# A change to a kernel

A Trainium2 kernel in raw Bass. Each change is traced through the code before it is run; then its result is given, and at the end why.

## The reference

~~~python
import numpy as np
import jax
import jax.numpy as jnp
def _softmax(x, axis=-1):
    return jax.nn.softmax(x, axis=axis)
def _gelu(x):
    return jax.nn.gelu(x, approximate=True)
def _silu(x):
    return jax.nn.silu(x)
def _sigmoid(x):
    return jax.nn.sigmoid(x)
def _layernorm(x, axis=-1, eps=1e-05):
    m = jnp.mean(x, axis=axis, keepdims=True)
    v = jnp.var(x, axis=axis, keepdims=True)
    return (x - m) / jnp.sqrt(v + eps)
def _scatter_add(tgt, idx, src, axis=0):
    return tgt.at[idx].add(src)
def _segment_sum(src, seg, n):
    return jax.ops.segment_sum(src, seg, n)
kernel_name = 'mk_rec_standalone_d1_rec_r8_3430cf'
def setup_inputs(seed: int=0):
    np.random.seed(seed)
    _w = jnp.asarray
    def _rec_inputs():
        import jax
        import jax.numpy as jnp
        _rk = jax.random.key(seed)
        r_state = -0.000928989 + 1.00043 * jax.random.normal(jax.random.fold_in(_rk, 1), (1024, 256), jnp.float32)
        r_token = jax.random.randint(jax.random.fold_in(_rk, 2), (1024,), 49, 31986, jnp.int32)
        return (r_state, r_token)
    r_state, r_token = _rec_inputs()
    def _L0_rec_setup():
        import jax, jax.numpy as jnp
        import numpy as np
        VOCAB = 4000
        HIDDEN = 256
        NLAYERS = 6
        BATCH = 512
        key = jax.random.key(seed)
        k1, k2, k3, k4 = jax.random.split(key, 4)
        state = jax.random.normal(k1, (BATCH, HIDDEN), dtype=jnp.float32)
        token = jax.random.randint(k2, (BATCH,), 0, VOCAB, dtype=jnp.int32)
        ih = jax.random.normal(k3, (NLAYERS, VOCAB, HIDDEN), dtype=jnp.float32) * 0.02
        hh = jax.random.normal(k4, (NLAYERS, HIDDEN, HIDDEN), dtype=jnp.float32) * 0.02
        return {'state': state, 'token': token, 'ih': ih, 'hh': hh}
    _L0_rec_all = _L0_rec_setup()
    _L0_rec_in = {k: v for k, v in _L0_rec_all.items() if k in ('ih', 'hh')}
    del _L0_rec_all
    return {'r_state': r_state, 'r_token': r_token, 'L0_rec_ih': _L0_rec_in['ih'], 'L0_rec_hh': _L0_rec_in['hh']}
def reference(r_state, r_token, L0_rec_ih, L0_rec_hh):
    import jax
    import jax.numpy as jnp
    def _L0_rec_ref(state, token, ih, hh):
        import jax, jax.numpy as jnp
        import numpy as np
        VOCAB = 4000
        HIDDEN = 256
        NLAYERS = 6
        BATCH = 512
        n_layers = ih.shape[0]
        for i in range(n_layers):
            gate = ih[i][token]
            state = jnp.tanh(state + jnp.matmul(state, hh[i]) * gate)
        return state
    y = _L0_rec_ref(r_state, r_token, L0_rec_ih, L0_rec_hh)
    return y
_drawn_inputs = setup_inputs
def setup_inputs(seed=0):
    import zlib
    import numpy as np
    out = dict(_drawn_inputs(seed))
    spreads = {}
    factors = {'L0_rec_ih': 3.854, 'L0_rec_hh': 3.835}
    for name, (base, spread) in spreads.items():
        noise = np.random.default_rng([zlib.crc32(name.encode()), seed]).standard_normal(out[name].shape)
        drawn = base * np.exp(spread * noise) if base else spread * noise
        out[name] = jnp.asarray(drawn.astype(out[name].dtype))
    for name, factor in factors.items():
        out[name] = (out[name] * factor).astype(out[name].dtype)
    return out
~~~

## The kernel

This version passes the check below.

~~~python
import concourse.bass as bass
from concourse import mybir
from contextlib import ExitStack
P = 128
BATCH = 1024
HIDDEN = 256
LAYERS = 6
VOCAB = 4000
KC = HIDDEN // P
QUARTERS = 4
LAST_QUARTER = QUARTERS - 1
QB = BATCH // QUARTERS
TILES = BATCH // P
TPQ = TILES // QUARTERS
PART_LAYERS = [4, 2]
PARTS = len(PART_LAYERS)
FIRST_LAYER = [sum(PART_LAYERS[:h]) for h in range(PARTS)]
STEPS = LAYERS * QUARTERS
LAST_LAYER = STEPS - QUARTERS
WARM_UP = 18
FIRST_SPLIT = QUARTERS
WEIGHTS_AFTER = {2: (0, 2), 3: (0, 6), 4: (1, 0), 5: (1, 2)}
DVE_LOW_STATE = [0, 1, 2, 3]
POOL_LOW_STATE = list(range(4, LAST_LAYER))
ORDER = [0, 1, 2, 4, 3] + list(range(5, STEPS))
AT = {n: k for k, n in enumerate(ORDER)}
GATHER_BEHIND = [5, 7, 9, 11, 13]
def recurrent_cells(nc, state_t, token, gate_rows, hh, out_t):
    f32, f32r = mybir.dt.float32, mybir.dt.float32r
    i32, u32 = mybir.dt.int32, mybir.dt.uint32
    ALU, ACT = mybir.AluOpType, mybir.ActivationFunctionType
    state_v = state_t.rearrange("(c p) (q b) -> q p c b", p=P, q=QUARTERS)
    out_v = out_t.rearrange("(c p) (q b) -> q p c b", p=P, q=QUARTERS)
    out_tile = out_t.rearrange("(c p) (t b) -> t p c b", p=P, t=TILES)
    w_v = hh.rearrange("l (c p) n -> l p c n", p=P)
    with ExitStack() as ctx:
        def sb(name, shape, dt):
            return ctx.enter_context(nc.sbuf_tensor(name, shape, dt))
        def sem(name):
            return ctx.enter_context(nc.semaphore(name))
        tok = sb("tok", [P, TILES], i32)
        tok_held = sb("tok_held", [P, TILES], f32)
        wrap = sb("wrap", [P, TILES], f32)
        row_of = sb("row_of", [P, TILES], i32)
        gate = [sb(f"gate{h}", [P, TILES, PART_LAYERS[h] * HIDDEN], f32) for h in range(PARTS)]
        w = sb("w", [P, LAYERS, KC, HIDDEN], f32)
        wr = sb("wr", [P, LAYERS, KC, 2, HIDDEN], f32r)
        s = sb("s", [P, QUARTERS, KC, QB], f32)
        sh = sb("sh", [P, QUARTERS, KC, QB], f32r)
        sl = sb("sl", [P, QUARTERS, KC, QB], f32r)
        pre = sb("pre", [P, QUARTERS, KC, QB], f32)
        gp = sb("gp", [P, QUARTERS, TPQ, HIDDEN], f32)
        ident = sb("ident", [P, P], f32)
        prod = [ctx.enter_context(nc.psum_tensor(f"prod{q}", [P, TPQ, HIDDEN], f32)) for q in range(QUARTERS)]
        turned = [ctx.enter_context(nc.psum_tensor(f"turned{q}", [P, KC, QB], f32)) for q in range(QUARTERS)]
        last_prod = [prod[LAST_QUARTER], prod[0]]
        last_turned = [turned[LAST_QUARTER], turned[0]]
        tok_in = sem("tok_in")
        state_in = [sem(f"state_in{q}") for q in range(QUARTERS)]
        w_in = [sem(f"w_in{l}") for l in range(LAYERS)]
        gate_in = [[sem(f"gate_in{h}_{t}") for t in range(TILES)] for h in range(PARTS)]
        ident_zero = sem("ident_zero")
        ident_ready = sem("ident_ready")
        index_step = sem("index_step")
        rows_ready = sem("rows_ready")
        wh_ready = sem("wh_ready")
        wl_ready = sem("wl_ready")
        sh_ready = sem("sh_ready")
        sl_dve = sem("sl_dve")
        sl_pool = sem("sl_pool")
        prod_ready = sem("prod_ready")
        gated = sem("gated")
        turn_ready = sem("turn_ready")
        pre_ready = sem("pre_ready")
        s_ready = sem("s_ready")
        out_done = sem("out_done")
        def wait_sh(eng, n):
            eng.wait_ge(sh_ready, AT[n - QUARTERS] + 1)
        def wait_sl(eng, n):
            made = n - QUARTERS
            if made in DVE_LOW_STATE:
                eng.wait_ge(sl_dve, DVE_LOW_STATE.index(made) + 1)
            else:
                eng.wait_ge(sl_pool, POOL_LOW_STATE.index(made) + 1)
        with nc.Block() as block:
            @block.sync
            def _(sp):
                def load_state(q):
                    sp.dma_start(s[:, q], state_v[q]).then_inc(state_in[q], 16)
                def load_weights(l):
                    sp.dma_start(w[:, l], w_v[l]).then_inc(w_in[l], 16)
                sp.dma_start(tok[:, :], token).then_inc(tok_in, 16)
                load_state(0)
                load_weights(0)
                load_state(1)
                sp.wait_ge(rows_ready, 1)
                load_state(2)
                load_weights(1)
                load_state(3)
                for l, (h, t) in WEIGHTS_AFTER.items():
                    sp.wait_ge(gate_in[h][t], 16)
                    load_weights(l)
                for q in range(QUARTERS - 1):
                    sp.wait_ge(s_ready, AT[LAST_LAYER + q] + 1)
                    sp.dma_start(out_v[q], s[:, q]).then_inc(out_done, 16)
                for t in range(TPQ):
                    sp.wait_ge(s_ready, STEPS + t)
                    sp.dma_start(out_tile[LAST_QUARTER * TPQ + t],
                                 s[:, LAST_QUARTER, :, t * P:(t + 1) * P]).then_inc(out_done, 16)
                sp.wait_ge(out_done, 16 * (QUARTERS - 1 + TPQ))
            @block.gpsimd
            def _(pool):
                nc.gpsimd.memset(ident[:, :], 0.0).then_inc(ident_zero, 1)
                pool.wait_ge(ident_zero, 1)
                nc.gpsimd.affine_select(out=ident[:, :], in_=ident[:, :], compare_op=ALU.not_equal, fill=1.0,
                                        base=0, pattern=[[-1, P]], channel_multiplier=1).then_inc(ident_ready, 1)
                def gather(h, t):
                    nc.gpsimd.indirect_dma_start(
                        gate[h][:, t], None, gate_rows[h],
                        bass.IndirectOffsetOnAxis(row_of[:, t:t + 1].bitcast(u32), 0),
                    ).then_inc(gate_in[h][t], 16)
                def low_state(n):
                    q = n % QUARTERS
                    pool.wait_ge(s_ready, AT[n] + 1)
                    nc.gpsimd.tensor_tensor(sl[:, q], s[:, q], sh[:, q].bitcast(f32), ALU.subtract).then_inc(sl_pool, 1)
                pool.wait_ge(rows_ready, 1)
                for t in range(TILES):
                    gather(0, t)
                for t in range(3):
                    gather(1, t)
                for n in POOL_LOW_STATE:
                    low_state(n)
                    if n in GATHER_BEHIND:
                        gather(1, 3 + GATHER_BEHIND.index(n))
            @block.scalar
            def _(act):
                def round_weights(l):
                    act.wait_ge(w_in[l], 16)
                    nc.scalar.copy(wr[:, l, :, 0], w[:, l]).then_inc(wh_ready, 1)
                def tanh(n):
                    q = n % QUARTERS
                    act.wait_ge(pre_ready, AT[n] + 1)
                    if n < LAST_LAYER:
                        nc.scalar.activation(sh[:, q], pre[:, q], ACT.Tanh).then_inc(sh_ready, 1)
                    nc.scalar.activation(s[:, q], pre[:, q], ACT.Tanh).then_inc(s_ready, 1)
                round_weights(1)
                for n in ORDER[:-1]:
                    tanh(n)
                    if n in (1, 5, 9, 13):
                        round_weights((n + 7) // QUARTERS)
                q = LAST_QUARTER
                for t in range(TPQ):
                    act.wait_ge(pre_ready, STEPS + t)
                    at = slice(t * P, (t + 1) * P)
                    nc.scalar.activation(s[:, q, :, at], pre[:, q, :, at], ACT.Tanh).then_inc(s_ready, 1)
            @block.vector
            def _(dve):
                dve.wait_ge(tok_in, 16)
                nc.vector.tensor_scalar(tok_held[:, :], tok[:, :], -float(VOCAB), float(VOCAB - 1), ALU.max, ALU.min).then_inc(index_step, 1)
                dve.wait_ge(index_step, 1)
                nc.vector.tensor_scalar(wrap[:, :], tok_held[:, :], 0.0, float(VOCAB), ALU.is_lt, ALU.mult).then_inc(index_step, 1)
                dve.wait_ge(index_step, 2)
                nc.vector.tensor_tensor(row_of[:, :], tok_held[:, :], wrap[:, :], ALU.add).then_inc(rows_ready, 1)
                def low_weights(l):
                    dve.wait_ge(wh_ready, l)
                    nc.vector.tensor_tensor(wr[:, l, :, 1], w[:, l], wr[:, l, :, 0].bitcast(f32), ALU.subtract).then_inc(wl_ready, 1)
                def low_state(n):
                    q = n % QUARTERS
                    dve.wait_ge(s_ready, AT[n] + 1)
                    nc.vector.tensor_tensor(sl[:, q], s[:, q], sh[:, q].bitcast(f32), ALU.subtract).then_inc(sl_dve, 1)
                def gates_of(n, t):
                    l, q = divmod(n, QUARTERS)
                    h = max(h for h in range(PARTS) if FIRST_LAYER[h] <= l)
                    at = (l - FIRST_LAYER[h]) * HIDDEN
                    return h, gate[h][:, q * TPQ + t[0]:q * TPQ + t[-1] + 1, at:at + HIDDEN]
                def gating(n):
                    q = n % QUARTERS
                    h, gates = gates_of(n, range(TPQ))
                    dve.wait_ge(prod_ready, AT[n] + 1)
                    for t in range(TPQ):
                        dve.wait_ge(gate_in[h][q * TPQ + t], 16)
                    nc.vector.tensor_tensor(gp[:, q], prod[q][:, :, :], gates, ALU.mult).then_inc(gated, 1)
                def sum_up(n):
                    q = n % QUARTERS
                    dve.wait_ge(turn_ready, AT[n] + 1)
                    nc.vector.tensor_tensor(pre[:, q], turned[q][:, :, :], s[:, q], ALU.add).then_inc(pre_ready, 1)
                gating(0)
                low_weights(1)
                sum_up(0)
                gating(1)
                low_state(0)
                sum_up(1)
                gating(2)
                gating(4)
                sum_up(2)
                low_state(1)
                low_weights(2)
                gating(3)
                sum_up(4)
                low_state(2)
                gating(5)
                sum_up(3)
                sum_up(5)
                low_state(3)
                gating(6)
                for n in range(7, STEPS - 1):
                    gating(n)
                    if n in (9, 13, 17):
                        low_weights((n + 3) // QUARTERS)
                    sum_up(n - 1)
                q, n = LAST_QUARTER, STEPS - 1
                for t in range(TPQ):
                    h, gates = gates_of(n, [t])
                    dve.wait_ge(prod_ready, STEPS + t)
                    nc.vector.tensor_tensor(gp[:, q, t:t + 1], last_prod[t][:, t:t + 1, :], gates, ALU.mult).then_inc(gated, 1)
                    if t == 0:
                        sum_up(n - 1)
                for t in range(TPQ):
                    at = slice(t * P, (t + 1) * P)
                    dve.wait_ge(turn_ready, STEPS + t)
                    nc.vector.tensor_tensor(pre[:, q, :, at], last_turned[t][:, :, at], s[:, q, :, at], ALU.add).then_inc(pre_ready, 1)
            @block.tensor
            def _(pe):
                def plain(n):
                    l, q = divmod(n, QUARTERS)
                    pe.wait_ge(w_in[l], 16)
                    pe.wait_ge(state_in[q], 16)
                    for t in range(TPQ):
                        for c in range(KC):
                            last = nc.tensor.matmul(prod[q][:, t, :], s[:, q, c, t * P:(t + 1) * P], w[:, l, c, :],
                                                    start=c == 0, stop=c == KC - 1)
                    last.then_inc(prod_ready, 1)
                def high(n, tiles, banks):
                    l, q = divmod(n, QUARTERS)
                    pe.wait_ge(wl_ready, l)
                    wait_sh(pe, n)
                    for half in range(2):
                        for t in tiles:
                            for c in range(KC):
                                nc.tensor.matmul(banks[t][:, t, :], sh[:, q, c, t * P:(t + 1) * P], wr[:, l, c, half],
                                                 start=half == 0 and c == 0 and t == tiles[0], stop=False,
                                                 skip_group_check=True)
                def low(n, tiles, banks):
                    l, q = divmod(n, QUARTERS)
                    wait_sl(pe, n)
                    for t in tiles:
                        for c in range(KC):
                            last = nc.tensor.matmul(banks[t][:, t, :], sl[:, q, c, t * P:(t + 1) * P], wr[:, l, c, 0],
                                                    start=False, stop=c == KC - 1, skip_group_check=True)
                    last.then_inc(prod_ready, 1)
                def turns(n, tiles, banks):
                    q = n % QUARTERS
                    for t in tiles:
                        for c in range(KC):
                            last = nc.tensor.transpose(banks[t][:, c, t * P:(t + 1) * P],
                                                       gp[:, q, t, c * P:(c + 1) * P], ident[:, :])
                    last.then_inc(turn_ready, 1)
                def turn(n):
                    pe.wait_ge(gated, AT[n] + 1)
                    turns(n, range(TPQ), [turned[n % QUARTERS]] * TPQ)
                def product(n):
                    high(n, range(TPQ), [prod[n % QUARTERS]] * TPQ)
                    low(n, range(TPQ), [prod[n % QUARTERS]] * TPQ)
                pe.wait_ge(ident_ready, 1)
                for _ in range(WARM_UP):
                    nc.tensor.transpose(turned[0][:, 0, 0:P], ident[:, :], ident[:, :])
                plain(0)
                plain(1)
                turn(0)
                plain(2)
                high(4, range(TPQ), [prod[0]] * TPQ)
                turn(1)
                low(4, range(TPQ), [prod[0]] * TPQ)
                plain(3)
                turn(2)
                turn(4)
                product(5)
                turn(3)
                high(6, range(TPQ), [prod[2]] * TPQ)
                turn(5)
                low(6, range(TPQ), [prod[2]] * TPQ)
                for n in range(7, STEPS - 1):
                    product(n)
                    turn(n - 1)
                n, q = STEPS - 1, LAST_QUARTER
                for t in range(TPQ):
                    if t == 1:
                        pe.wait_ge(gated, AT[LAST_LAYER] + 1)
                    high(n, [t], last_prod)
                    low(n, [t], last_prod)
                    if t == 0:
                        turn(n - 1)
                for t in range(TPQ):
                    pe.wait_ge(gated, STEPS + t)
                    if t == 1:
                        pe.wait_ge(pre_ready, AT[LAST_LAYER] + 1)
                    turns(n, [t], last_turned)
def kernel(r_state, r_token, L0_rec_ih, L0_rec_hh):
    import numpy as _np
    import concourse.bacc as _bacc
    from concourse import mybir as _mybir
    from concourse.bass_utils import run_bass_kernel_spmd as _run
    ih = _np.asarray(L0_rec_ih).transpose(1, 0, 2)
    arrays = {
        "state_t": _np.ascontiguousarray(_np.asarray(r_state).T),
        "token": _np.ascontiguousarray(_np.asarray(r_token).reshape(TILES, P).T),
        "hh": _np.ascontiguousarray(_np.asarray(L0_rec_hh)),
    }
    for h, l in enumerate(FIRST_LAYER):
        arrays[f"gates{h}"] = _np.ascontiguousarray(ih[:, l:l + PART_LAYERS[h]]).reshape(VOCAB, -1)
    nc = _bacc.Bacc("TRN2", target_bir_lowering=False, num_devices=1)
    dram = {n: nc.dram_tensor(f"{n}_dram", a.shape, _mybir.dt.from_np(a.dtype), kind="ExternalInput").ap() for n, a in arrays.items()}
    out_t = nc.dram_tensor("out_t_dram", (HIDDEN, BATCH), _mybir.dt.float32, kind="ExternalOutput").ap()
    recurrent_cells(nc, dram["state_t"], dram["token"], [dram[f"gates{h}"] for h in range(PARTS)], dram["hh"], out_t)
    r = _run(nc, [{f"{n}_dram": a for n, a in arrays.items()}], core_ids=[0])
    return _np.ascontiguousarray(r.results[0]["out_t_dram"].T)
~~~

## The check

Each version is built for the chip and then run in the instruction-level simulator with its race detector on. The run must end, and the outputs must be finite and agree with the reference within bounds. A version can fail by a data race, a semaphore race, a deadlock, NaN or inf, wrong values, a read of memory that it has not written, or a refusal by the build. The simulator fills memory that was never written with NaN and refuses most reads of bytes that still belong to an earlier tile.

## Change 1, to the kernel above

~~~diff
--- before.py
+++ after.py
@@ -12,23 +12,26 @@
 QB = BATCH // QUARTERS
 TILES = BATCH // P
 TPQ = TILES // QUARTERS
-PART_LAYERS = [4, 2]
+PART_LAYERS = [6]
 PARTS = len(PART_LAYERS)
 FIRST_LAYER = [sum(PART_LAYERS[:h]) for h in range(PARTS)]
 STEPS = LAYERS * QUARTERS
 LAST_LAYER = STEPS - QUARTERS
-WARM_UP = 18
-FIRST_SPLIT = QUARTERS
-WEIGHTS_AFTER = {2: (0, 2), 3: (0, 6), 4: (1, 0), 5: (1, 2)}
+WARM_UP = 8
+PIECES = [(0, 2), (2, 2), (4, 1), (5, 1)]
+DVE_FILLS = [(0, 0, 1), (2, 0, 2), (0, 1, 1), (0, 2, 2), (2, 2, 2), (0, 4, 2), (2, 4, 2)]
+ACT_FILLS = [(1, 0, 1), (3, 0, 2), (1, 1, 1), (1, 2, 2), (3, 2, 2), (1, 4, 2), (3, 4, 2)]
+DMA_FILLS = [6, 7]
 DVE_LOW_STATE = [0, 1, 2, 3]
-POOL_LOW_STATE = list(range(4, LAST_LAYER))
-ORDER = [0, 1, 2, 4, 3] + list(range(5, STEPS))
-AT = {n: k for k, n in enumerate(ORDER)}
-GATHER_BEHIND = [5, 7, 9, 11, 13]
+POOL_LOW_STATE = [4, 5, 6, 8, 7] + list(range(9, LAST_LAYER))
+DVE_LOW_WEIGHTS = [1, 2]
+POOL_LOW_WEIGHTS = {5: 3, 9: 4, 13: 5}
+ROUND_BEHIND = {0: 2, 4: 3, 8: 4, 12: 5}
 def recurrent_cells(nc, state_t, token, gate_rows, hh, out_t):
     f32, f32r = mybir.dt.float32, mybir.dt.float32r
     i32, u32 = mybir.dt.int32, mybir.dt.uint32
     ALU, ACT = mybir.AluOpType, mybir.ActivationFunctionType
+    table = gate_rows[0]
     state_v = state_t.rearrange("(c p) (q b) -> q p c b", p=P, q=QUARTERS)
     out_v = out_t.rearrange("(c p) (q b) -> q p c b", p=P, q=QUARTERS)
     out_tile = out_t.rearrange("(c p) (t b) -> t p c b", p=P, t=TILES)
@@ -38,11 +41,15 @@
             return ctx.enter_context(nc.sbuf_tensor(name, shape, dt))
         def sem(name):
             return ctx.enter_context(nc.semaphore(name))
+        def quarter_sems(name):
+            return [sem(f"{name}{q}") for q in range(QUARTERS)]
         tok = sb("tok", [P, TILES], i32)
         tok_held = sb("tok_held", [P, TILES], f32)
         wrap = sb("wrap", [P, TILES], f32)
         row_of = sb("row_of", [P, TILES], i32)
-        gate = [sb(f"gate{h}", [P, TILES, PART_LAYERS[h] * HIDDEN], f32) for h in range(PARTS)]
+        last_row = sb("last_row", [1, LAYERS * HIDDEN], f32)
+        ones = sb("ones", [1, P], f32)
+        gate = sb("gate", [P, TILES, LAYERS * HIDDEN], f32)
         w = sb("w", [P, LAYERS, KC, HIDDEN], f32)
         wr = sb("wr", [P, LAYERS, KC, 2, HIDDEN], f32r)
         s = sb("s", [P, QUARTERS, KC, QB], f32)
@@ -53,35 +60,48 @@
         ident = sb("ident", [P, P], f32)
         prod = [ctx.enter_context(nc.psum_tensor(f"prod{q}", [P, TPQ, HIDDEN], f32)) for q in range(QUARTERS)]
         turned = [ctx.enter_context(nc.psum_tensor(f"turned{q}", [P, KC, QB], f32)) for q in range(QUARTERS)]
+        spread = [bank.rearrange("p c b -> p (c b)")[:, 0:count * HIDDEN]
+                  for bank, (_, count) in zip([turned[1], turned[2], turned[3], prod[3]], PIECES)]
         last_prod = [prod[LAST_QUARTER], prod[0]]
         last_turned = [turned[LAST_QUARTER], turned[0]]
         tok_in = sem("tok_in")
-        state_in = [sem(f"state_in{q}") for q in range(QUARTERS)]
+        row_in = sem("row_in")
+        state_in = quarter_sems("state_in")
         w_in = [sem(f"w_in{l}") for l in range(LAYERS)]
-        gate_in = [[sem(f"gate_in{h}_{t}") for t in range(TILES)] for h in range(PARTS)]
+        gate_in = [sem(f"gate_in{t}") for t in range(TILES)]
+        fill_in = {t: sem(f"fill_in{t}") for t in DMA_FILLS}
         ident_zero = sem("ident_zero")
         ident_ready = sem("ident_ready")
+        ones_ready = sem("ones_ready")
         index_step = sem("index_step")
         rows_ready = sem("rows_ready")
+        spread_ready = sem("spread_ready")
+        filled_dve = sem("filled_dve")
+        filled_act = sem("filled_act")
         wh_ready = sem("wh_ready")
-        wl_ready = sem("wl_ready")
-        sh_ready = sem("sh_ready")
-        sl_dve = sem("sl_dve")
-        sl_pool = sem("sl_pool")
-        prod_ready = sem("prod_ready")
-        gated = sem("gated")
-        turn_ready = sem("turn_ready")
-        pre_ready = sem("pre_ready")
-        s_ready = sem("s_ready")
+        wl_dve = sem("wl_dve")
+        wl_pool = sem("wl_pool")
+        prod_ready = quarter_sems("prod_ready")
+        gated = quarter_sems("gated")
+        turn_ready = quarter_sems("turn_ready")
+        pre_ready = quarter_sems("pre_ready")
+        sh_ready = quarter_sems("sh_ready")
+        s_ready = quarter_sems("s_ready")
+        sl_dve = quarter_sems("sl_dve")
+        sl_pool = quarter_sems("sl_pool")
+        end_prod = sem("end_prod")
+        end_gated = sem("end_gated")
+        end_turn = sem("end_turn")
+        end_pre = sem("end_pre")
+        end_s = sem("end_s")
         out_done = sem("out_done")
-        def wait_sh(eng, n):
-            eng.wait_ge(sh_ready, AT[n - QUARTERS] + 1)
-        def wait_sl(eng, n):
-            made = n - QUARTERS
-            if made in DVE_LOW_STATE:
-                eng.wait_ge(sl_dve, DVE_LOW_STATE.index(made) + 1)
-            else:
-                eng.wait_ge(sl_pool, POOL_LOW_STATE.index(made) + 1)
+        def done(n):
+            return n // QUARTERS + 1
+        def columns(i):
+            first, count = PIECES[i]
+            return slice(first * HIDDEN, (first + count) * HIDDEN)
+        def fills_of(t, fills):
+            return max(i + 1 for i, (_, first, count) in enumerate(fills) if first <= t < first + count)
         with nc.Block() as block:
             @block.sync
             def _(sp):
@@ -90,21 +110,21 @@
                 def load_weights(l):
                     sp.dma_start(w[:, l], w_v[l]).then_inc(w_in[l], 16)
                 sp.dma_start(tok[:, :], token).then_inc(tok_in, 16)
-                load_state(0)
-                load_weights(0)
-                load_state(1)
-                sp.wait_ge(rows_ready, 1)
-                load_state(2)
+                for q in range(QUARTERS):
+                    load_state(q)
                 load_weights(1)
-                load_state(3)
-                for l, (h, t) in WEIGHTS_AFTER.items():
-                    sp.wait_ge(gate_in[h][t], 16)
+                for t in DMA_FILLS:
+                    sp.dma_start(gate[:, t], table[VOCAB - 1:VOCAB, :].to_broadcast([P, LAYERS * HIDDEN])).then_inc(fill_in[t], 16)
+                for l in range(2, LAYERS):
                     load_weights(l)
                 for q in range(QUARTERS - 1):
-                    sp.wait_ge(s_ready, AT[LAST_LAYER + q] + 1)
+                    sp.wait_ge(s_ready[q], LAYERS)
                     sp.dma_start(out_v[q], s[:, q]).then_inc(out_done, 16)
                 for t in range(TPQ):
-                    sp.wait_ge(s_ready, STEPS + t)
+                    if t == 0:
+                        sp.wait_ge(s_ready[LAST_QUARTER], LAYERS)
+                    else:
+                        sp.wait_ge(end_s, t)
                     sp.dma_start(out_tile[LAST_QUARTER * TPQ + t],
                                  s[:, LAST_QUARTER, :, t * P:(t + 1) * P]).then_inc(out_done, 16)
                 sp.wait_ge(out_done, 16 * (QUARTERS - 1 + TPQ))
@@ -114,76 +134,95 @@
                 pool.wait_ge(ident_zero, 1)
                 nc.gpsimd.affine_select(out=ident[:, :], in_=ident[:, :], compare_op=ALU.not_equal, fill=1.0,
                                         base=0, pattern=[[-1, P]], channel_multiplier=1).then_inc(ident_ready, 1)
-                def gather(h, t):
+                def gather(t):
+                    if t in DMA_FILLS:
+                        pool.wait_ge(fill_in[t], 16)
+                    else:
+                        pool.wait_ge(filled_dve, fills_of(t, DVE_FILLS))
+                        pool.wait_ge(filled_act, fills_of(t, ACT_FILLS))
                     nc.gpsimd.indirect_dma_start(
-                        gate[h][:, t], None, gate_rows[h],
+                        gate[:, t], None, table,
                         bass.IndirectOffsetOnAxis(row_of[:, t:t + 1].bitcast(u32), 0),
-                    ).then_inc(gate_in[h][t], 16)
+                        bounds_check=VOCAB - 2, oob_is_err=False,
+                    ).then_inc(gate_in[t], 16)
                 def low_state(n):
                     q = n % QUARTERS
-                    pool.wait_ge(s_ready, AT[n] + 1)
-                    nc.gpsimd.tensor_tensor(sl[:, q], s[:, q], sh[:, q].bitcast(f32), ALU.subtract).then_inc(sl_pool, 1)
+                    pool.wait_ge(s_ready[q], done(n))
+                    nc.gpsimd.tensor_tensor(sl[:, q], s[:, q], sh[:, q].bitcast(f32), ALU.subtract).then_inc(sl_pool[q], 1)
+                def low_weights(l):
+                    pool.wait_ge(wh_ready, l)
+                    nc.gpsimd.tensor_tensor(wr[:, l, :, 1], w[:, l], wr[:, l, :, 0].bitcast(f32), ALU.subtract).then_inc(wl_pool, 1)
                 pool.wait_ge(rows_ready, 1)
                 for t in range(TILES):
-                    gather(0, t)
-                for t in range(3):
-                    gather(1, t)
+                    gather(t)
                 for n in POOL_LOW_STATE:
                     low_state(n)
-                    if n in GATHER_BEHIND:
-                        gather(1, 3 + GATHER_BEHIND.index(n))
+                    if n in POOL_LOW_WEIGHTS:
+                        low_weights(POOL_LOW_WEIGHTS[n])
             @block.scalar
             def _(act):
+                act.dma_start(last_row[:, :], table[VOCAB - 1:VOCAB, :]).then_inc(row_in, 16)
+                act.dma_start(w[:, 0], w_v[0]).then_inc(w_in[0], 16)
+                def fill(i, t, count):
+                    act.wait_ge(spread_ready, i + 1)
+                    nc.scalar.copy(gate[:, t:t + count, columns(i)],
+                                   spread[i].unsqueeze(1).to_broadcast([P, count, PIECES[i][1] * HIDDEN])).then_inc(filled_act, 1)
                 def round_weights(l):
                     act.wait_ge(w_in[l], 16)
                     nc.scalar.copy(wr[:, l, :, 0], w[:, l]).then_inc(wh_ready, 1)
                 def tanh(n):
                     q = n % QUARTERS
-                    act.wait_ge(pre_ready, AT[n] + 1)
+                    act.wait_ge(pre_ready[q], done(n))
                     if n < LAST_LAYER:
-                        nc.scalar.activation(sh[:, q], pre[:, q], ACT.Tanh).then_inc(sh_ready, 1)
-                    nc.scalar.activation(s[:, q], pre[:, q], ACT.Tanh).then_inc(s_ready, 1)
+                        nc.scalar.activation(sh[:, q], pre[:, q], ACT.Tanh).then_inc(sh_ready[q], 1)
+                    nc.scalar.activation(s[:, q], pre[:, q], ACT.Tanh).then_inc(s_ready[q], 1)
+                for i, t, count in ACT_FILLS:
+                    fill(i, t, count)
                 round_weights(1)
-                for n in ORDER[:-1]:
+                for n in [0, 1, 2, 4, 3, 5, 6, 8, 7] + list(range(9, STEPS - 1)):
                     tanh(n)
-                    if n in (1, 5, 9, 13):
-                        round_weights((n + 7) // QUARTERS)
+                    if n in ROUND_BEHIND:
+                        round_weights(ROUND_BEHIND[n])
                 q = LAST_QUARTER
-                for t in range(TPQ):
-                    act.wait_ge(pre_ready, STEPS + t)
-                    at = slice(t * P, (t + 1) * P)
-                    nc.scalar.activation(s[:, q, :, at], pre[:, q, :, at], ACT.Tanh).then_inc(s_ready, 1)
+                act.wait_ge(pre_ready[q], LAYERS)
+                nc.scalar.activation(s[:, q, :, 0:P], pre[:, q, :, 0:P], ACT.Tanh).then_inc(s_ready[q], 1)
+                act.wait_ge(end_pre, 1)
+                nc.scalar.activation(s[:, q, :, P:QB], pre[:, q, :, P:QB], ACT.Tanh).then_inc(end_s, 1)
             @block.vector
             def _(dve):
+                nc.vector.memset(ones[:, :], 1.0).then_inc(ones_ready, 1)
                 dve.wait_ge(tok_in, 16)
                 nc.vector.tensor_scalar(tok_held[:, :], tok[:, :], -float(VOCAB), float(VOCAB - 1), ALU.max, ALU.min).then_inc(index_step, 1)
                 dve.wait_ge(index_step, 1)
                 nc.vector.tensor_scalar(wrap[:, :], tok_held[:, :], 0.0, float(VOCAB), ALU.is_lt, ALU.mult).then_inc(index_step, 1)
                 dve.wait_ge(index_step, 2)
                 nc.vector.tensor_tensor(row_of[:, :], tok_held[:, :], wrap[:, :], ALU.add).then_inc(rows_ready, 1)
+                def fill(i, t, count):
+                    dve.wait_ge(spread_ready, i + 1)
+                    nc.vector.tensor_copy(gate[:, t:t + count, columns(i)],
+                                          spread[i].unsqueeze(1).to_broadcast([P, count, PIECES[i][1] * HIDDEN])).then_inc(filled_dve, 1)
                 def low_weights(l):
                     dve.wait_ge(wh_ready, l)
-                    nc.vector.tensor_tensor(wr[:, l, :, 1], w[:, l], wr[:, l, :, 0].bitcast(f32), ALU.subtract).then_inc(wl_ready, 1)
+                    nc.vector.tensor_tensor(wr[:, l, :, 1], w[:, l], wr[:, l, :, 0].bitcast(f32), ALU.subtract).then_inc(wl_dve, 1)
                 def low_state(n):
                     q = n % QUARTERS
-                    dve.wait_ge(s_ready, AT[n] + 1)
-                    nc.vector.tensor_tensor(sl[:, q], s[:, q], sh[:, q].bitcast(f32), ALU.subtract).then_inc(sl_dve, 1)
-                def gates_of(n, t):
+                    dve.wait_ge(s_ready[q], done(n))
+                    nc.vector.tensor_tensor(sl[:, q], s[:, q], sh[:, q].bitcast(f32), ALU.subtract).then_inc(sl_dve[q], 1)
+                def gates_of(n, first, count):
                     l, q = divmod(n, QUARTERS)
-                    h = max(h for h in range(PARTS) if FIRST_LAYER[h] <= l)
-                    at = (l - FIRST_LAYER[h]) * HIDDEN
-                    return h, gate[h][:, q * TPQ + t[0]:q * TPQ + t[-1] + 1, at:at + HIDDEN]
+                    return gate[:, q * TPQ + first:q * TPQ + first + count, l * HIDDEN:(l + 1) * HIDDEN]
                 def gating(n):
                     q = n % QUARTERS
-                    h, gates = gates_of(n, range(TPQ))
-                    dve.wait_ge(prod_ready, AT[n] + 1)
+                    dve.wait_ge(prod_ready[q], done(n))
                     for t in range(TPQ):
-                        dve.wait_ge(gate_in[h][q * TPQ + t], 16)
-                    nc.vector.tensor_tensor(gp[:, q], prod[q][:, :, :], gates, ALU.mult).then_inc(gated, 1)
+                        dve.wait_ge(gate_in[q * TPQ + t], 16)
+                    nc.vector.tensor_tensor(gp[:, q], prod[q][:, :, :], gates_of(n, 0, TPQ), ALU.mult).then_inc(gated[q], 1)
                 def sum_up(n):
                     q = n % QUARTERS
-                    dve.wait_ge(turn_ready, AT[n] + 1)
-                    nc.vector.tensor_tensor(pre[:, q], turned[q][:, :, :], s[:, q], ALU.add).then_inc(pre_ready, 1)
+                    dve.wait_ge(turn_ready[q], done(n))
+                    nc.vector.tensor_tensor(pre[:, q], turned[q][:, :, :], s[:, q], ALU.add).then_inc(pre_ready[q], 1)
+                for i, t, count in DVE_FILLS:
+                    fill(i, t, count)
                 gating(0)
                 low_weights(1)
                 sum_up(0)
@@ -192,33 +231,36 @@
                 sum_up(1)
                 gating(2)
                 gating(4)
+                low_state(1)
                 sum_up(2)
-                low_state(1)
                 low_weights(2)
+                low_state(2)
                 gating(3)
                 sum_up(4)
-                low_state(2)
                 gating(5)
                 sum_up(3)
                 sum_up(5)
                 low_state(3)
                 gating(6)
-                for n in range(7, STEPS - 1):
+                gating(8)
+                sum_up(6)
+                gating(7)
+                sum_up(8)
+                gating(9)
+                sum_up(7)
+                for n in range(10, STEPS - 1):
                     gating(n)
-                    if n in (9, 13, 17):
-                        low_weights((n + 3) // QUARTERS)
                     sum_up(n - 1)
                 q, n = LAST_QUARTER, STEPS - 1
-                for t in range(TPQ):
-                    h, gates = gates_of(n, [t])
-                    dve.wait_ge(prod_ready, STEPS + t)
-                    nc.vector.tensor_tensor(gp[:, q, t:t + 1], last_prod[t][:, t:t + 1, :], gates, ALU.mult).then_inc(gated, 1)
-                    if t == 0:
-                        sum_up(n - 1)
-                for t in range(TPQ):
-                    at = slice(t * P, (t + 1) * P)
-                    dve.wait_ge(turn_ready, STEPS + t)
-                    nc.vector.tensor_tensor(pre[:, q, :, at], last_turned[t][:, :, at], s[:, q, :, at], ALU.add).then_inc(pre_ready, 1)
+                dve.wait_ge(prod_ready[q], LAYERS)
+                nc.vector.tensor_tensor(gp[:, q, 0:1], last_prod[0][:, 0:1, :], gates_of(n, 0, 1), ALU.mult).then_inc(gated[q], 1)
+                sum_up(n - 1)
+                dve.wait_ge(end_prod, 1)
+                nc.vector.tensor_tensor(gp[:, q, 1:2], last_prod[1][:, 1:2, :], gates_of(n, 1, 1), ALU.mult).then_inc(end_gated, 1)
+                dve.wait_ge(turn_ready[q], LAYERS)
+                nc.vector.tensor_tensor(pre[:, q, :, 0:P], last_turned[0][:, :, 0:P], s[:, q, :, 0:P], ALU.add).then_inc(pre_ready[q], 1)
+                dve.wait_ge(end_turn, 1)
+                nc.vector.tensor_tensor(pre[:, q, :, P:QB], last_turned[1][:, :, P:QB], s[:, q, :, P:QB], ALU.add).then_inc(end_pre, 1)
             @block.tensor
             def _(pe):
                 def plain(n):
@@ -229,72 +271,95 @@
                         for c in range(KC):
                             last = nc.tensor.matmul(prod[q][:, t, :], s[:, q, c, t * P:(t + 1) * P], w[:, l, c, :],
                                                     start=c == 0, stop=c == KC - 1)
-                    last.then_inc(prod_ready, 1)
+                    last.then_inc(prod_ready[q], 1)
+                def wait_low_weights(l):
+                    if l in DVE_LOW_WEIGHTS:
+                        pe.wait_ge(wl_dve, l)
+                    else:
+                        pe.wait_ge(wl_pool, l - len(DVE_LOW_WEIGHTS))
+                def wait_low_state(n):
+                    q = n % QUARTERS
+                    if n in DVE_LOW_STATE:
+                        pe.wait_ge(sl_dve[q], done(n))
+                    else:
+                        pe.wait_ge(sl_pool[q], done(n) - 1)
                 def high(n, tiles, banks):
                     l, q = divmod(n, QUARTERS)
-                    pe.wait_ge(wl_ready, l)
-                    wait_sh(pe, n)
+                    wait_low_weights(l)
+                    pe.wait_ge(sh_ready[q], l)
                     for half in range(2):
                         for t in tiles:
                             for c in range(KC):
                                 nc.tensor.matmul(banks[t][:, t, :], sh[:, q, c, t * P:(t + 1) * P], wr[:, l, c, half],
                                                  start=half == 0 and c == 0 and t == tiles[0], stop=False,
                                                  skip_group_check=True)
-                def low(n, tiles, banks):
+                def low(n, tiles, banks, ready):
                     l, q = divmod(n, QUARTERS)
-                    wait_sl(pe, n)
+                    wait_low_state(n - QUARTERS)
                     for t in tiles:
                         for c in range(KC):
                             last = nc.tensor.matmul(banks[t][:, t, :], sl[:, q, c, t * P:(t + 1) * P], wr[:, l, c, 0],
                                                     start=False, stop=c == KC - 1, skip_group_check=True)
-                    last.then_inc(prod_ready, 1)
-                def turns(n, tiles, banks):
+                    last.then_inc(ready, 1)
+                def turns(n, tiles, banks, ready):
                     q = n % QUARTERS
                     for t in tiles:
                         for c in range(KC):
                             last = nc.tensor.transpose(banks[t][:, c, t * P:(t + 1) * P],
                                                        gp[:, q, t, c * P:(c + 1) * P], ident[:, :])
-                    last.then_inc(turn_ready, 1)
+                    last.then_inc(ready, 1)
                 def turn(n):
-                    pe.wait_ge(gated, AT[n] + 1)
-                    turns(n, range(TPQ), [turned[n % QUARTERS]] * TPQ)
+                    q = n % QUARTERS
+                    pe.wait_ge(gated[q], done(n))
+                    turns(n, range(TPQ), [turned[q]] * TPQ, turn_ready[q])
                 def product(n):
-                    high(n, range(TPQ), [prod[n % QUARTERS]] * TPQ)
-                    low(n, range(TPQ), [prod[n % QUARTERS]] * TPQ)
+                    q = n % QUARTERS
+                    high(n, range(TPQ), [prod[q]] * TPQ)
+                    low(n, range(TPQ), [prod[q]] * TPQ, prod_ready[q])
                 pe.wait_ge(ident_ready, 1)
                 for _ in range(WARM_UP):
                     nc.tensor.transpose(turned[0][:, 0, 0:P], ident[:, :], ident[:, :])
+                pe.wait_ge(ones_ready, 1)
+                pe.wait_ge(row_in, 16)
+                for i in range(len(PIECES)):
+                    nc.tensor.matmul(spread[i], ones[:, :], last_row[:, columns(i)],
+                                     start=True, stop=True).then_inc(spread_ready, 1)
                 plain(0)
                 plain(1)
+                plain(2)
                 turn(0)
-                plain(2)
-                high(4, range(TPQ), [prod[0]] * TPQ)
+                pe.wait_ge(filled_act, len(ACT_FILLS))
+                plain(3)
+                pe.wait_ge(filled_dve, len(DVE_FILLS))
                 turn(1)
-                low(4, range(TPQ), [prod[0]] * TPQ)
-                plain(3)
+                product(4)
                 turn(2)
+                product(5)
                 turn(4)
-                product(5)
+                product(6)
                 turn(3)
-                high(6, range(TPQ), [prod[2]] * TPQ)
                 turn(5)
-                low(6, range(TPQ), [prod[2]] * TPQ)
-                for n in range(7, STEPS - 1):
+                product(8)
+                turn(6)
+                product(7)
+                turn(8)
+                product(9)
+                turn(7)
+                for n in range(10, STEPS - 1):
                     product(n)
                     turn(n - 1)
                 n, q = STEPS - 1, LAST_QUARTER
-                for t in range(TPQ):
-                    if t == 1:
-                        pe.wait_ge(gated, AT[LAST_LAYER] + 1)
-                    high(n, [t], last_prod)
-                    low(n, [t], last_prod)
-                    if t == 0:
-                        turn(n - 1)
-                for t in range(TPQ):
-                    pe.wait_ge(gated, STEPS + t)
-                    if t == 1:
-                        pe.wait_ge(pre_ready, AT[LAST_LAYER] + 1)
-                    turns(n, [t], last_turned)
+                high(n, [0], last_prod)
+                low(n, [0], last_prod, prod_ready[q])
+                turn(n - 1)
+                pe.wait_ge(gated[0], LAYERS)
+                high(n, [1], last_prod)
+                low(n, [1], last_prod, end_prod)
+                pe.wait_ge(gated[q], LAYERS)
+                turns(n, [0], last_turned, turn_ready[q])
+                pe.wait_ge(end_gated, 1)
+                pe.wait_ge(pre_ready[0], LAYERS)
+                turns(n, [1], last_turned, end_turn)
 def kernel(r_state, r_token, L0_rec_ih, L0_rec_hh):
     import numpy as _np
     import concourse.bacc as _bacc
~~~

### Trace

1. Hunks in order.
 - Constants: `PART_LAYERS = [6]` gives one table; fill lists, low-weights lists and rounding lists are new; `ORDER`, `AT`, `GATHER_BEHIND` go.
 - Buffers: `last_row` [1,1536], `ones` [1,128], one `gate` [P,8,1536]; `spread` views on turned[1], turned[2], turned[3], prod[3].
 - Semaphores: per-quarter sets replace the global counters; `end_*`, `fill_in`, `filled_dve`, `filled_act`, `spread_ready`, `row_in`, `ones_ready` are new.
 - Sync: loads reordered, two broadcast fills of gate tiles 6 and 7, output waits changed.
 - Pool: gathers wait for fills and carry `bounds_check=VOCAB - 2, oob_is_err=False`; layers 3 to 5 low weights move here.
 - Scalar: two loads, seven fills, new tanh order. Vector: memset, seven fills, new order and tail. Tensor: four spreading matmuls, two fill waits, new order and tail.

2. Removed names. `AT`, `ORDER`, `wait_sh`, `wait_sl`, `gate_in[h][t]` and `FIRST_SPLIT` have no remaining use in the result. `gates_of` now returns only an access pattern and all three callers use it so. `kernel` builds only gates0, shape (4000, 1536), matching `table`.

3. Do the fills cover every byte a skipped row leaves? Pieces cover columns 0:512, 512:1024, 1024:1280, 1280:1536. Vector takes piece 0 on tiles 0, 1, 2-3, 4-5 and piece 2 on 0-1, 2-3, 4-5; Scalar does the same for pieces 1 and 3. Tiles 6 and 7 come whole from DRAM row 3999. Index 3999 exceeds 3998, so that row is left as filled; lower indices are overwritten by their own row. Row 3999 is exactly what the fill holds, so clamped tokens get the right gate. The skill does not say how the bounds field acts; the argument names read as skip without error.

4. Fill against gather, both writing gate[:, t]. `fills_of`: t=0 gives 2 and 2; t=1 gives 3; t=2,3 give 5; t=4,5 give 7. Every list entry touching t has an index at or below that maximum. VectorE and ScalarE are strict FIFO, per the Trainium skill's PSUM page, so counts identify the instructions. Tiles 6 and 7 wait `fill_in[t]` at 16, one DMA per semaphore. Gating waits `gate_in` for both tiles. Ordered.

5. Spread operands: ones is 1×128 stationary, last_row slice 1×512 or 1×256 moving, both on partition 0. The output is at most 512 fp32, one bank. `ones_ready` and `row_in` precede the matmuls. A product with 1.0 over K=1 reproduces the row. The broadcast read has a zero step in a middle free dimension, with the partition still dim 0. Vector and Scalar may read PSUM; Pool never touches it.

6. Banks. Eight 2 KiB tensors fill eight banks. Vector reads turned[1] and turned[3]; Scalar reads turned[2] and prod[3]. Meanwhile Tensor writes prod[0], prod[1], prod[2] and turned[0]. Does a later write catch a reader? `plain(3)` on prod[3] follows `filled_act` at 7, which also releases turned[2] before `turn(2)`. `turn(1)` on turned[1] follows `filled_dve` at 7, also covering turned[3]. No PE write lands in a bank still being read.

7. Start-up cycle test. Fills need spread_ready 1 to 4, issued before any plain. `turn(0)` needs gating(0), which needs gather 0 and 1, which need early fills, rows_ready and the Pool queue; none need `plain(3)`. Pool's gathers 6 and 7 wait only for Sync DMAs that have no earlier wait. It moves.

8. Reordered middle, Vector against Tensor. product(4) needs wl_dve 1, sh_ready[0] 1, sl_dve[0] 1; low_weights(1) and low_state(0) come before gating(4). product(5) needs low_state(1), now right after gating(4). turn(2) precedes product(5) and gating(2) was earlier, so sum_up(2) is met. product(6) needs low_state(2): before gating(3), itself fed by plain(3). turn(3) and turn(5) follow; sum_up(4), gating(5), sum_up(3), sum_up(5) match.

9. Next: low_state(3) waits tanh(3), met by sum_up(3). gating(8) needs product(8), which needs sl_pool[0] at done(4)-1 = 1, Pool's first low_state. sum_up(6) needs turn(6), after product(8) and with gating(6) earlier. product(7) needs sl_dve[3] 1. turn(8), product(9) with sl_pool[1] 1, turn(7) match sum_up(8), gating(9), sum_up(7). Scalar's 6, 8, 7, 9 equals the order of sums. No cycle.

10. Pool weights. After low_state(5), low_weights(3) waits wh_ready 3, raised behind tanh(4). After 9 it waits 4, behind tanh(8); after 13 it waits 5, behind tanh(12). product(12) waits wl_pool 1, sh_ready[0] 3, sl_pool[0] 2 from states 4 and 8; product(16) and (20) wait wl_pool 2 and 3. All are reached without later work.

11. Reuse across layers with separate counters. prod[q] is rewritten after sh_ready[q], which follows pre_ready, turn_ready and gated, so the old gating has finished. turned[q], gp[q] and pre[q] follow the same ring. Is s[q] overwritten while Pool subtracts? The next tanh depends on prod_ready, after low, after sl_pool. sl itself is rewritten only after s_ready, behind the product that read it. Each ring semaphore has one incrementing engine, so its thresholds are unambiguous.

12. Tail, n=23. Five earlier trips put prod_ready[3], gated[3], turn_ready[3], pre_ready[3] and s_ready[3] at 5; the t=0 half makes each 6 = LAYERS. sl_pool[3] reaches 4 from states 7, 11, 15, 19; sh_ready[3] reaches 5. The t=1 half writes prod[0] after gated[0] 6 and turned[0] after pre_ready[0] 6, so gating(20) and sum_up(20) are through. Its chain uses end_* at 1. Sync waits 6, then end_s 1; out_done totals 80 from five DMAs, matching 16*(3+2).

13. First reads of loads: w[:,0] now comes through Scalar into w_in[0], waited by plain. Rounding waits w_in[l]; Vector and Pool inherit it through wh_ready. State is waited by plain and reaches sum_up through the chain. About 70 semaphores stay under the 256 on the core, of which some are reserved, and SBUF grows by about 6.5 KiB to some 131 KiB.

14. Weighing: no failing place was met. The riskiest access is the gather leaving rows 3999 untouched over pre-filled bytes; `pool.wait_ge(filled_dve, fills_of(t, DVE_FILLS))` with its two partners orders it. A residual doubt is the bounds field and broadcast helpers. The forecast is a pass.

Verdict before the run: it passes the check (chance of passing: 86 in 100).

### Result

The version passed the check. It also gave the right result on a Trainium2 chip.

## Why change 1 passed

A near version failed with a data race:

~~~text
PsumBankConflict: PSUM bank conflict (core 0): Activation READ(turned3) and the earlier DVE READ(turned3) both use PSUM bank 7, partitions 0-31, and nothing orders them: the earlier instruction is DVE instruction #9 and engine Activation is only synchronized with DVE instructions through #1.
Prior Instruction I-273 : DVE TensorCopy wait:S[spread_ready]>=3 out=[dt.float32@gate_set+4096:[[12288, 128], [1536, 2], [1, 512]]] in=[dt.float32@turned3_set:[[512, 128], [0, 2], [1, 512]]]  update:S[filled_dve]++1
[cut]
~~~

From that version to this one (the hunks that bear on the fault; 2 others are left out):

~~~diff
--- before.py
+++ after.py
@@ -19,8 +19,7 @@
 LAST_LAYER = STEPS - QUARTERS
 WARM_UP = 8
-THIRDS = 3
-THIRD = LAYERS * HIDDEN // THIRDS
-DVE_FILLS = [(0, 0, 1), (0, 1, 1), (2, 0, 1), (0, 2, 2), (2, 2, 2), (0, 4, 2)]
-ACT_FILLS = [(1, 0, 1), (1, 1, 1), (2, 1, 1), (1, 2, 2), (1, 4, 2), (2, 4, 2)]
+PIECES = [(0, 2), (2, 2), (4, 1), (5, 1)]
+DVE_FILLS = [(0, 0, 1), (2, 0, 2), (0, 1, 1), (0, 2, 2), (2, 2, 2), (0, 4, 2), (2, 4, 2)]
+ACT_FILLS = [(1, 0, 1), (3, 0, 2), (1, 1, 1), (1, 2, 2), (3, 2, 2), (1, 4, 2), (3, 4, 2)]
 DMA_FILLS = [6, 7]
 DVE_LOW_STATE = [0, 1, 2, 3]
@@ -62,5 +61,6 @@
         prod = [ctx.enter_context(nc.psum_tensor(f"prod{q}", [P, TPQ, HIDDEN], f32)) for q in range(QUARTERS)]
         turned = [ctx.enter_context(nc.psum_tensor(f"turned{q}", [P, KC, QB], f32)) for q in range(QUARTERS)]
-        spread = [turned[1 + i].rearrange("p c b -> p (c b)") for i in range(THIRDS)]
+        spread = [bank.rearrange("p c b -> p (c b)")[:, 0:count * HIDDEN]
+                  for bank, (_, count) in zip([turned[1], turned[2], turned[3], prod[3]], PIECES)]
         last_prod = [prod[LAST_QUARTER], prod[0]]
         last_turned = [turned[LAST_QUARTER], turned[0]]
@@ -163,6 +166,6 @@
                 def fill(i, t, count):
                     act.wait_ge(spread_ready, i + 1)
-                    nc.scalar.copy(gate[:, t:t + count, i * THIRD:(i + 1) * THIRD],
-                                   spread[i].unsqueeze(1).to_broadcast([P, count, THIRD])).then_inc(filled_act, 1)
+                    nc.scalar.copy(gate[:, t:t + count, columns(i)],
+                                   spread[i].unsqueeze(1).to_broadcast([P, count, PIECES[i][1] * HIDDEN])).then_inc(filled_act, 1)
                 def round_weights(l):
                     act.wait_ge(w_in[l], 16)
@@ -197,6 +200,6 @@
                 def fill(i, t, count):
                     dve.wait_ge(spread_ready, i + 1)
-                    nc.vector.tensor_copy(gate[:, t:t + count, i * THIRD:(i + 1) * THIRD],
-                                          spread[i].unsqueeze(1).to_broadcast([P, count, THIRD])).then_inc(filled_dve, 1)
+                    nc.vector.tensor_copy(gate[:, t:t + count, columns(i)],
+                                          spread[i].unsqueeze(1).to_broadcast([P, count, PIECES[i][1] * HIDDEN])).then_inc(filled_dve, 1)
                 def low_weights(l):
                     dve.wait_ge(wh_ready, l)
@@ -326,7 +329,7 @@
                 plain(2)
                 turn(0)
+                pe.wait_ge(filled_act, len(ACT_FILLS))
                 plain(3)
                 pe.wait_ge(filled_dve, len(DVE_FILLS))
-                pe.wait_ge(filled_act, len(ACT_FILLS))
                 turn(1)
                 product(4)
~~~

The place most easily broken is the gate fill, where DVE and Activation read PSUM at the same time with nothing ordering them. The PSUM page states the rule: two different engines must not access one bank × quadrant together, and it names ScalarE read with VectorE read as a collision. The message applies the same rule.

Here `DVE_FILLS` uses only pieces 0 and 2, and `ACT_FILLS` only pieces 1 and 3. The list `[turned[1], turned[2], turned[3], prod[3]]` gives each piece its own 2 KiB bank. DVE therefore reads turned[1] and turned[3], Activation turned[2] and prod[3], and no bank has two readers.

The near version cut the row in three. Both lists named piece 2, which was turned[3]: DVE `(2, 0, 1), (2, 2, 2)`, Activation `(2, 1, 1), (2, 4, 2)`. The printed DVE copy, with `spread_ready` at 3 and element offset 4096 = 2·1536 + 1024, is `(2, 2, 2)`. The Activation read is one of its two piece-2 fills; which one is not printed.

Using prod[3] as a fourth bank brings a new write hazard with `plain(3)`. `pe.wait_ge(filled_act, len(ACT_FILLS))`, now placed before it, closes that.

The trace in hindsight. Step 6 decided it: it recorded which engine reads which spread bank, and closed the writes into prod[3], turned[1] and turned[2]. It asked only whether "a later write" catches a reader, so the reader-against-reader hazard, the one the near version hit, was never posed, although the recorded facts close it.

Step 3 rested on a reading of the argument name `oob_is_err`, and step 14 kept the bounds field and broadcast helpers as doubts. The simulator pass settles both for the check, and the right result on the chip settles them there for this input.

To carry over. When a change lets DVE and Activation share work out of PSUM, list every bank each engine reads as well as writes, because two unordered readers of one bank × quadrant already collide. When a borrowed bank is written again later, check that the writer waits for its readers.
